# A change to a kernel

A Trainium2 kernel in raw Bass. Each change is traced through the code before it is run; then its result is given, and at the end why.

## The inputs

From the reference program:

~~~python
kernel_name = 'mk_prb_d1_jaxref_r8_9901a1'
~~~

The reference program's inputs, by name, type and shape:

~~~text
L0_attn_x: float32 [2, 512, 256]
L0_attn_Wq: float32 [256, 256]
L0_attn_Wk: float32 [256, 64]
L0_attn_Wv: float32 [256, 64]
L0_attn_Wo: float32 [256, 256]
L0_ffn_SU_ug: float32 [256]
L0_ffn_SU_dp: float32 [1024]
L0_ffn_Wscale_ug: float32 [2048]
L0_ffn_Wscale_dp: float32 [256]
L0_ffn_W_up: float32 [1024, 256]
L0_ffn_W_gate: float32 [1024, 256]
L0_ffn_W_down: float32 [256, 1024]
~~~

## The kernel

This version passes the check below. Parts that the changes do not touch are left out, as marked.

~~~python
from contextlib import ExitStack
import concourse.bass as bass
from concourse import mybir
ALU = mybir.AluOpType
ACT = mybir.ActivationFunctionType
AX = mybir.AxisListType
F32 = mybir.dt.float32
F32R = mybir.dt.float32r
BF16 = mybir.dt.bfloat16
P = 128
B, S, E = 2, 512, 256
TOK = B * S
NH, NKV = 16, 4
D = E // NH
R = NH // NKV
F = 1024
KE = E // P
KF = F // P
C = S // P
T = TOK // P
NG = B * NKV
EPS = 1e-5
SCALE = float(D) ** -0.5
MASKED = -1.0e30
Q_PART = (0, 0, 0, 1, 1, 2)
K_PART = (0, 1, 2, 0, 1, 0)
TERMS = len(Q_PART)
MAX_ROW = TERMS * D
STACK = MAX_ROW + 2
PV_ORDER = (0, 1, 3, 2)
TILES = [(b, what) for b in range(B) for what in ("kv", "q0", "q1", "f0", "f1")]
TILE_BANK = (4, 5, 6, 7, 1, 0, 2, 3, 1, 0)
STACKED = [i for i, (b, what) in enumerate(TILES) if what[0] != "f"]
TURN_BANK = ((0, 1), (2, 3))
V_BANK = (0, 2)
HAD_BANK = (2, 3, 6, 7)
OPENING = [("T", 0), ("H", 0), (0,), (1,), ("V", 0), ("T", 1), (2,), (3,), (4,), (5,), (6,), ("F", 0),
           ("F", 1), (7,), (8,), ("F", 2), (9,), ("V", 1), ("F", 3)]
AHEAD = sum(step[0] == "F" for step in OPENING)
S_UNITS = [(3, (0, 1)), (3, (2, 3)), (0, (0, 1, 2, 3)), (1, (0, 1, 2, 3)), (2, (0, 1)), (2, (2, 3))]
NS = len(S_UNITS)
MT_UNIT = 2
NT = 5
FFN = [(b, n) for b in range(B) for n in range(KF)]
EARLY = 2
H_RING = 3
SLOTS = (NG - EARLY) * NT
PAUSE = 3 * KF
GU_RING = 4
def ffn_bank(u):
    return 4 + 2 * (u % 2)
def t_bank(i):
    return 4 + 2 * (i % 2)
def split_after(slot):
    n, r = divmod(slot + 4, 3)
    return n if r == 0 and n >= 0 else None
LAST_SPLIT = max(split_after(slot) or 0 for slot in range(SLOTS))
POOL_SPLITS = 2
def block_kernel(nc, x, xT, wqkv, wgu, wd, wo, vec, cst, yT, parts_dram):
    with ExitStack() as ctx:
        def sb(name, shape, dt, c=ctx):
            return c.enter_context(nc.sbuf_tensor(name, shape, dt))
        def sem(name):
            return ctx.enter_context(nc.semaphore(name))
        q_stack = sb("q_stack", [P, B * NH, S], BF16)
        k_stack = sb("k_stack", [P, NG, S], BF16)
        v_ones = sb("v_ones", [P, B, C, NKV, 32], F32)
        cst_sb = sb("cst_sb", [P, 3, P], F32)
        ident = cst_sb[:, 0, :]
# ... lines 70 to 82 left out
        mv = sb("mv", [P, T, 2], F32)
        var_eps = sb("var_eps", [P, T], F32)
        rstd = sb("rstd", [P, T], F32)
        rowmax = sb("rowmax", [P, NG, C, R], F32)
        negmax = sb("negmax", [P, NG, C, 2, R], BF16)
        negmaxT = sb("negmaxT", [2 * R, 2, S], BF16)
        recip = sb("recip", [P, C, R], F32)
        wd_b = sb("wd_b", [P, KF, E], F32)
        h_sb = [sb("h_b0", [P, KF, S], F32), None]
        with ExitStack() as c:
            xh = sb("xh", [P, KE, TOK // 2], F32R, c)
            xl = sb("xl", [P, KE, TOK // 2], F32R, c)
            xh1 = sb("xh1", [P, KE, TOK // 2], F32R, c)
            xl1 = sb("xl1", [P, KE, TOK // 2], F32R, c)
        xh, xl = [xh, xh1], [xl, xl1]
        h_sb[1] = sb("h_b1", [P, KF, S], F32)
# ... lines 99 to 104 left out
        with ExitStack() as c:
# ... lines 106 to 114 left out
            fh = sb("fh", [P, KE, TOK], F32R, c)
            fl = sb("fl", [P, KE, TOK], F32R, c)
            silu = sb("silu", [P, 2, S], F32, c)
            up = sb("up", [P, 2, S], F32, c)
        probs = sb("probs", [P, 2, NT, 2 * S], F32)
        acc = sb("acc", [P, KE, TOK], F32)
        o_sb = sb("o_sb", [P, T, E], F32)
        with ExitStack() as c:
            oT_sb = sb("oT_sb", [P, 2, S], F32, c)
        out_sb = sb("out_sb", [P, 2, S], F32)
        h_hi = sb("h_hi", [P, H_RING, S], F32R)
        h_lo = sb("h_lo", [P, H_RING, S], F32R)
        oh = sb("oh", [P, KE, TOK], F32R)
        ol = sb("ol", [P, KE, TOK], F32R)
        wo_sb = sb("wo_sb", [P, KE, E], F32)
        wo_h = sb("wo_h", [P, KE, E], F32R)
        wo_l = sb("wo_l", [P, KE, E], F32R)
        bank = ctx.enter_context(nc.psum_tensor("bank", [P, 8, S], F32))
# ... lines 133 to 139 left out
        st_y = [sem(f"st_y{i}") for i in range(B * KE)]
# ... lines 141 to 161 left out
        negmaxT_done = sem("negmaxT_done")
# ... lines 163 to 167 left out
        w2_hi, w2_lo = sem("w2_hi"), sem("w2_lo")
        h_hi_done, h_lo_done = sem("h_hi_done"), sem("h_lo_done")
        h_used = sem("h_used")
        t_done = sem("t_done")
        exp_done = sem("exp_done")
        probs_masked = sem("probs_masked")
        pv_done = sem("pv_done")
        oT_out = sem("oT_out")
        o_turned = sem("o_turned")
        recip_done, o_done = sem("recip_done"), sem("o_done")
        acc_done = sem("acc_done")
        wo_hi, wo_lo = sem("wo_hi"), sem("wo_lo")
        ot_done = sem("ot_done")
        oh_done, ol_done = sem("oh_done"), sem("ol_done")
        attn_done = sem("attn_done")
        y_done = sem("y_done")
        block = ctx.enter_context(nc.Block())
        def toks(b):
            return slice(b * S, (b + 1) * S)
        @block.sync
        def _(sp):
            x_t = x.rearrange("(t p) e -> p t e", p=P)
            for i in range(2):
                sp.dma_start(x_sb[:, 2 * i:2 * i + 2, :], x_t[:, 2 * i:2 * i + 2, :]).then_inc(ld_x[i], 16)
            sp.dma_start(wd_b[:, :, :], wd.rearrange("(k p) n -> p k n", p=P)).then_inc(ld_wd, 16)
            sp.dma_start(wqkv_sb[:, :, :], wqkv.rearrange("(k p) n -> p k n", p=P)).then_inc(ld_wqkv, 16)
            for i in range(2, 4):
                sp.dma_start(x_sb[:, 2 * i:2 * i + 2, :], x_t[:, 2 * i:2 * i + 2, :]).then_inc(ld_x[i], 16)
            wgu_t = wgu.rearrange("(k p) n -> p k n", p=P)
            def load_gate_up(n):
                if n >= GU_RING:
                    sp.wait_ge(wgu_hi, n - GU_RING + 1)
                    sp.wait_ge(wgu_lo, n - GU_RING + 1)
                sp.dma_start(wgu_sb[:, n % GU_RING, :, :],
                             wgu_t[:, :, n * 2 * P:(n + 1) * 2 * P]).then_inc(ld_wgu[n % GU_RING], 16)
            for n in range(GU_RING):
                load_gate_up(n)
            def store_stack(j):
                b, what = TILES[STACKED[j]]
                sp.wait_ge(tile_first, STACKED[j] + 1)
                sp.wait_ge(part_m, j + 1)
                sp.wait_ge(part_l, j + 1)
                rows = slice(0, 64 if what == "kv" else P)
                sp.dma_start(parts_dram[j, rows], part[rows, j, :, :]).then_inc(st_parts[j], 16)
            def load_stack(j):
                b, what = TILES[STACKED[j]]
                sp.wait_ge(st_parts[j], 16)
                rows = slice(0, 64 if what == "kv" else P)
                src = parts_dram[j, rows].rearrange("(h d) a t -> a d h t", d=D)
                for blk in range(TERMS):
# ... lines 218 to 220 left out
                    else:
                        h0 = b * NH + int(what[1]) * NH // 2
                        dst = q_stack[blk * D:(blk + 1) * D, h0:h0 + NH // 2, :]
                        a = Q_PART[blk]
                    sp.dma_start(dst, src[a]).then_inc(ld_stack[j], 16)
            store_stack(0)
            store_stack(1)
# ... lines 228 to 240 left out
            for g in range(NG):
                sp.wait_ge(negmaxT_done, g + 1)
                for p in range(2):
                    sp.dma_start(q_stack[MAX_ROW + p:MAX_ROW + p + 1, g * R:(g + 1) * R, :],
                                 negmaxT[p * R:(p + 1) * R, g % 2, :]).then_inc(st_max[g], 16)
                if g == NG - EARLY - 1:
                    sp.wait_ge(h_done, len(FFN))
                    sp.dma_start(wo_sb[:, :, :], wo.rearrange("(k p) n -> p k n", p=P)).then_inc(ld_wo, 16)
                    sp.dma_start(acc[:, :, :], xT.rearrange("(k p) n -> p k n", p=P)).then_inc(ld_xT, 16)
            for i in range(B * KE):
                sp.wait_ge(y_done, i + 1)
                b, m = divmod(i, KE)
                sp.dma_start(yT[m * P:(m + 1) * P, toks(b)], out_sb[:, i % 2, :]).then_inc(st_y[i], 16)
            for i in range(B * KE):
                sp.wait_ge(st_y[i], 16)
        @block.gpsimd
        def _(pool):
            pool.memset(half[:, :], -0.5).then_inc(filled, 1)
            pool.wait_ge(filled, 1)
            pool.memset(v_ones[:, :, :, :, :], 1.0).then_inc(filled, 1)
            pool.wait_ge(filled, 2)
            for i in range(T // 2):
                pool.wait_ge(stat_done, 3 * (i + 1))
                pool.tensor_tensor(rstd[:, 2 * i:2 * i + 2], var_eps[:, 2 * i:2 * i + 2], half[:, :],
                                   ALU.pow).then_inc(rstd_done, 1)
                if i == 1:
                    pool.wait_ge(wqkv_hi, 1)
                    pool.wait_ge(ld_wqkv, 16)
                    pool.tensor_tensor(wqkv_l[:, :, :], wqkv_sb[:, :, :], wqkv_h[:, :, :].bitcast(F32),
                                       ALU.subtract).then_inc(wqkv_lo, 1)
            def gate_up_lo(n):
                pool.wait_ge(wgu_hi, n + 1)
                pool.wait_ge(ld_wgu[n % GU_RING], 16 * (n // GU_RING + 1))
                cols = slice(n * 2 * P, (n + 1) * 2 * P)
                pool.tensor_tensor(wgu_l[:, :, cols], wgu_sb[:, n % GU_RING, :, :],
                                   wgu_h[:, :, cols].bitcast(F32), ALU.subtract).then_inc(wgu_lo, 1)
            def hadamard_stage(s):
                src, dst = (wd_b, wd_a) if s % 2 else (wd_a, wd_b)
                if s:
                    pool.wait_ge(stage_done, 2 * s)
                else:
                    pool.wait_ge(had_out, 4)
                a = src[:, :, :].rearrange("p (u two w) n -> p two u (w n)", two=2, w=1 << s)
                o = dst[:, :, :].rearrange("p (u two w) n -> p two u (w n)", two=2, w=1 << s)
                pool.tensor_tensor(o[:, 0], a[:, 0], a[:, 1], ALU.add).then_inc(stage_done, 1)
                pool.tensor_tensor(o[:, 1], a[:, 0], a[:, 1], ALU.subtract).then_inc(stage_done, 1)
            for n in range(5):
                gate_up_lo(n)
# ... lines 289 to 292 left out
            gate_up_lo(7)
            pool.wait_ge(wgu_lo, KF)
            pool.memset(k_stack[MAX_ROW:MAX_ROW + 2, :, :], 1.0).then_inc(filled, 1)
            pool.wait_ge(filled, 3)
            hadamard_stage(2)
            pool.wait_ge(w2_hi, 1)
            pool.tensor_tensor(w2_l[:, :, :], wd_b[:, :, :], w2_h[:, :, :].bitcast(F32),
                               ALU.subtract).then_inc(w2_lo, 1)
            for u in range(KF, len(FFN)):
                b, n = FFN[u]
                pool.wait_ge(h_done, KF)
                pool.wait_ge(silu_done, u + 1)
                pool.wait_ge(up_out, u - KF + 1)
                pool.tensor_tensor(h_sb[b][:, n, :], up[:, u % 2, :], silu[:, u % 2, :],
                                   ALU.mult).then_inc(h_done, 1)
            def split_h(i):
                pool.wait_ge(h_hi_done, i + 1)
                pool.tensor_tensor(h_lo[:, i, :], h_sb[0][:, i, :], h_hi[:, i, :].bitcast(F32),
                                   ALU.subtract).then_inc(h_lo_done, 1)
            for i in range(NG * NT):
                g, k = divmod(i, NT)
                pool.wait_ge(exp_done, i + 1)
                u = probs[:, g % 2, k, :]
                if k < 2:
                    v, pattern = u.rearrange("p (h q) -> p h q", h=2)[:, :, 0:P], [[0, 2], [1, P]]
# ... lines 318 to 320 left out
                else:
                    v, pattern = u.rearrange("p (h q) -> p h q", h=4)[:, :, 0:P], [[0, 4], [1, P]]
                pool.affine_select(out=v, in_=v, pattern=pattern, compare_op=ALU.is_ge, fill=0.0, base=0,
                                   channel_multiplier=-1).then_inc(probs_masked, 1)
                n = split_after(i - EARLY * NT)
                if n in range(POOL_SPLITS):
                    split_h(n)
        @block.scalar
        def _(act):
            act.dma_start(cst_sb[:, :, :], cst.rearrange("(c p) n -> p c n", p=P)).then_inc(ld_cst, 16)
            act.dma_start(vec_sb[:, :], vec).then_inc(ld_vec, 16)
            act.wait_ge(filled, 1)
            act.activation(table_warm[:, :], half[:, 0:1], ACT.Silu)
            act.wait_ge(ld_cst, 16)
            act.copy(ident_bf[:, :], ident).then_inc(consts_cast, 1)
            act.copy(mask_bf[:, :], cst_sb[:, 2, :]).then_inc(consts_cast, 1)
            def gate_up_hi(n):
                act.wait_ge(ld_wgu[n % GU_RING], 16 * (n // GU_RING + 1))
                act.copy(wgu_h[:, :, n * 2 * P:(n + 1) * 2 * P],
                         wgu_sb[:, n % GU_RING, :, :]).then_inc(wgu_hi, 1)
            def x_hi(b, k):
                act.wait_ge(xT_done, KE * b + k + 1)
                act.copy(xh[b][:, k, :], bank[:, TURN_BANK[b][k], :]).then_inc(xh_done, 1)
            def tile_hi(i):
                b, what = TILES[i]
                act.wait_ge(tile_done, i + 1)
                ps = bank[:, TILE_BANK[i], :]
                if what[0] == "f":
                    act.copy(fh[:, int(what[1]), toks(b)], ps).then_inc(tile_first, 1)
                    return
                j = STACKED.index(i)
                if what == "kv":
                    act.copy(vT[64:P, b, :], ps[64:P, :]).then_inc(vT_done, 1)
                    act.copy(part[0:64, j, 0, :], ps[0:64, :]).then_inc(tile_first, 1)
                else:
                    act.copy(part[:, j, 0, :], ps).then_inc(tile_first, 1)
            def mid_part(i):
                if TILES[i][1][0] == "f":
                    return
                j = STACKED.index(i)
                rows = slice(0, 64 if TILES[i][1] == "kv" else P)
                act.wait_ge(tile_rest, i + 1)
                act.copy(part[rows, j, 1, :], rest[rows, j % 2, :]).then_inc(part_m, 1)
            def gate(u):
                b, n = FFN[u]
# ... lines 366 to 378 left out
            for kind, *at in OPENING:
                if kind == "T":
                    x_hi(at[0], 0)
                    x_hi(at[0], 1)
                    if at[0] == 0:
                        act.wait_ge(ld_wqkv, 16)
                        act.copy(wqkv_h[:, :, :], wqkv_sb[:, :, :]).then_inc(wqkv_hi, 1)
                    else:
                        gate_up_hi(0)
# ... lines 388 to 404 left out
            for u in range(AHEAD, len(FFN)):
# ... lines 406 to 408 left out
                if u == KF - 1:
                    act.wait_ge(stage_done, 6)
                    act.copy(w2_h[:, :, :], wd_b[:, :, :]).then_inc(w2_hi, 1)
            def exps(i):
                g, k = divmod(i, NT)
                act.wait_ge(t_done, i + 1)
                if g >= 2:
                    act.wait_ge(pv_done, C * (g - 2) + (1, 1, 3, 3, 4)[k])
                act.activation(probs[:, g % 2, k, :], bank[:, t_bank(i):t_bank(i) + 2, :], ACT.Exp,
                               scale=SCALE).then_inc(exp_done, 1)
            def split_h(i):
                b, n = divmod(i, KF)
                if i >= H_RING:
                    act.wait_ge(h_used, i - H_RING + 1)
                else:
                    act.wait_ge(h_done, len(FFN))
                act.copy(h_hi[:, i % H_RING, :], h_sb[b][:, n, :]).then_inc(h_hi_done, 1)
            act.wait_ge(wgu_lo, KF)
            for i in range(NG * NT):
                exps(i)
                slot = i - EARLY * NT
                if i == 9:
                    act.wait_ge(ld_wo, 16)
                    act.copy(wo_h[:, :, :], wo_sb[:, :, :]).then_inc(wo_hi, 1)
                if split_after(slot) is not None:
                    split_h(split_after(slot))
            def turned_hi(i):
                b, k = divmod(i, KE)
                act.wait_ge(ot_done, i + 1)
                act.copy(oh[:, k, toks(b)], bank[:, 4 + i, :]).then_inc(oh_done, 1)
            split_h(LAST_SPLIT + 1)
            turned_hi(0)
            turned_hi(1)
            for i in range(LAST_SPLIT + 2, B * KF):
                split_h(i)
            turned_hi(2)
            turned_hi(3)
        @block.vector
        def _(dve):
            def statistics(i):
                dve.wait_ge(ld_x[i], 16)
                for t in (2 * i, 2 * i + 1):
                    ins = dve.bn_stats(stats[:, t, :], x_sb[:, t, :])
                ins.then_inc(stat_done, 1)
                dve.wait_ge(stat_done, 3 * i + 1)
                for t in (2 * i, 2 * i + 1):
                    ins = dve.bn_aggr(mv[:, t, :], stats[:, t, :])
                ins.then_inc(stat_done, 1)
                dve.wait_ge(stat_done, 3 * i + 2)
                dve.tensor_scalar(var_eps[:, 2 * i:2 * i + 2], mv[:, 2 * i:2 * i + 2, 1], EPS, None,
                                  ALU.add).then_inc(stat_done, 1)
            def normalise(i):
                dve.wait_ge(rstd_done, i + 1)
                for t in (2 * i, 2 * i + 1):
                    dve.tensor_scalar(x_sb[:, t, :], x_sb[:, t, :], mv[:, t, 0:1], rstd[:, t:t + 1],
                                      ALU.subtract, ALU.mult).then_inc(norm_done, 1)
            def x_lo(b, k):
                dve.wait_ge(xh_done, KE * b + k + 1)
                dve.tensor_tensor(xl[b][:, k, :], bank[:, TURN_BANK[b][k], :], xh[b][:, k, :].bitcast(F32),
                                  ALU.subtract).then_inc(xl_done, 1)
            def tile_lo(i):
                b, what = TILES[i]
                dve.wait_ge(tile_first, i + 1)
                ps = bank[:, TILE_BANK[i], :]
                if what[0] == "f":
                    m = int(what[1])
                    dve.tensor_tensor(fl[:, m, toks(b)], ps, fh[:, m, toks(b)].bitcast(F32),
                                      ALU.subtract).then_inc(tile_rest, 1)
                    return
                j = STACKED.index(i)
# ... lines 479 to 481 left out
                dve.tensor_tensor(rest[rows, j % 2, :], ps[rows, :], part[rows, j, 0, :],
                                  ALU.subtract).then_inc(tile_rest, 1)
            def low_part(i):
                if TILES[i][1][0] == "f":
                    return
                j = STACKED.index(i)
                rows = slice(0, 64 if TILES[i][1] == "kv" else P)
                dve.wait_ge(part_m, j + 1)
                dve.tensor_tensor(part[rows, j, 2, :], rest[rows, j % 2, :], part[rows, j, 1, :],
                                  ALU.subtract).then_inc(part_l, 1)
            def v_out(b):
                dve.wait_ge(v_turned, b + 1)
                dve.wait_ge(filled, 2)
                dve.tensor_copy(v_ones[:, b, :, :, 0:D],
                                bank[:, V_BANK[b], 0:E].rearrange("p (c g d) -> p c g d", c=C, g=NKV)
                                ).then_inc(v_ready, 1)
# ... lines 498 to 509 left out
            for k in range(KE):
                for m in range(KE):
                    dve.tensor_scalar(had[:, k, m * P:(m + 1) * P], cst_sb[:, 1, :], su_ug[:, k:k + 1],
                                      -1.0 if k and m else 1.0, ALU.mult, ALU.mult).then_inc(had_ready, 1)
            dve.tensor_scalar(s_gate[:, :], s_gate_raw, 1.0 / 16, None, ALU.mult).then_inc(scales_ready, 1)
            dve.scalar_tensor_tensor(s_up[:, :], s_up_raw, 1.0 / 16, su_dp, ALU.mult,
                                     ALU.mult).then_inc(scales_ready, 1)
            dve.tensor_scalar(s_dp[:, :], s_dp_raw, 1.0 / 32, None, ALU.mult).then_inc(scales_ready, 1)
            def gated(u):
                b, n = FFN[u]
                dve.wait_ge(up_done, u + 1)
                dve.wait_ge(silu_done, u + 1)
                dve.scalar_tensor_tensor(h_sb[b][:, n, :], bank[:, ffn_bank(u) + 1, :], s_up[:, n:n + 1],
                                         silu[:, u % 2, :], ALU.mult, ALU.mult).then_inc(h_done, 1)
# ... lines 524 to 553 left out
            def turned_max(g, ps):
                if g >= 2:
                    dve.wait_ge(st_max[g - 2], 32)
                dve.tensor_copy(negmaxT[:, g % 2, :], ps.bitcast(BF16)[0:2 * R, 0:S]
                                ).then_inc(negmaxT_done, 1)
                dve.wait_ge(negmaxT_done, g + 1)
                dve.sem_inc(max_done, 1)
            def negated_max(g):
                dve.wait_ge(max_done, NS * (g + 1))
                dve.tensor_scalar(negmax[:, g, :, 0, :], rowmax[:, g, :, :], -1.0, None,
                                  ALU.mult).then_inc(negmax_done, 1)
                dve.wait_ge(negmax_done, 2 * g + 1)
                dve.scalar_tensor_tensor(negmax[:, g, :, 1, :], rowmax[:, g, :, :], -1.0,
                                         negmax[:, g, :, 0, :], ALU.mult, ALU.subtract
                                         ).then_inc(negmax_done, 1)
            for g in range(NG):
# ... lines 570 to 574 left out
                if 2 * g + AHEAD + 1 < KF:
                    gated(2 * g + AHEAD + 1)
            dve.wait_ge(s_done, NG * NS + 1)
            turned_max(NG - 1, bank[:, 1, :])
            def oT(g):
                dve.wait_ge(pv_done, C * (g + 1))
                dve.tensor_copy(oT_sb[:, g % 2, :], bank[:, 0, :]).then_inc(oT_out, 1)
            def normalised(g):
                b, kv = divmod(g, NKV)
                dve.wait_ge(o_turned, g + 1)
                v = bank[:, 1, :].rearrange("p (c r w) -> p c r w", c=C, r=R)
                dve.reciprocal(recip[:, :, :], v[:, :, :, D]).then_inc(recip_done, 1)
                dve.wait_ge(recip_done, g + 1)
                o = o_sb[:, b * C:(b + 1) * C, kv * R * D:(kv + 1) * R * D]
                dve.tensor_tensor(o.rearrange("p c (r d) -> p c r d", r=R), v[:, :, :, 0:D],
                                  recip[:, :, :].unsqueeze(3).to_broadcast([P, C, R, D]),
                                  ALU.mult).then_inc(o_done, 1)
            def split_h(i):
                b, n = divmod(i, KF)
                dve.wait_ge(h_hi_done, i + 1)
                if i == POOL_SPLITS:
                    dve.wait_ge(h_lo_done, i)
                dve.tensor_tensor(h_lo[:, i % H_RING, :], h_sb[b][:, n, :],
                                  h_hi[:, i % H_RING, :].bitcast(F32), ALU.subtract).then_inc(h_lo_done, 1)
            def add_ffn(b):
                dve.wait_ge(h_used, KF * (b + 1))
                dve.wait_ge(ld_xT, 16)
                for m in range(KE):
                    dve.scalar_tensor_tensor(acc[:, m, toks(b)], bank[:, 2 + m, :], s_dp[:, m:m + 1],
                                             acc[:, m, toks(b)], ALU.mult, ALU.add).then_inc(acc_done, 1)
            def turned_lo(i):
                b, k = divmod(i, KE)
                dve.wait_ge(oh_done, i + 1)
                dve.tensor_tensor(ol[:, k, toks(b)], bank[:, 4 + i, :], oh[:, k, toks(b)].bitcast(F32),
                                  ALU.subtract).then_inc(ol_done, 1)
            def result(i):
                b, m = divmod(i, KE)
                dve.wait_ge(attn_done, i + 1)
                dve.wait_ge(acc_done, i + 1)
                if i >= 2:
                    dve.wait_ge(st_y[i - 2], 16)
                dve.tensor_tensor(out_sb[:, i % 2, :], bank[:, 4 + i, :], acc[:, m, toks(b)],
                                  ALU.add).then_inc(y_done, 1)
            oT(0)
            dve.wait_ge(wo_hi, 1)
            dve.tensor_tensor(wo_l[:, :, :], wo_sb[:, :, :], wo_h[:, :, :].bitcast(F32),
                              ALU.subtract).then_inc(wo_lo, 1)
            for slot in range(SLOTS):
                g, k = divmod(slot + EARLY * NT, NT)
                if slot == 3:
                    normalised(0)
                if k == 3:
                    oT(g - 1)
                if slot == PAUSE - 1:
                    add_ffn(0)
                if k == 4:
                    normalised(g - 1)
                if (split_after(slot) or 0) >= POOL_SPLITS:
                    split_h(split_after(slot))
            split_h(LAST_SPLIT + 1)
            turned_lo(0)
            turned_lo(1)
            oT(NG - 1)
            split_h(LAST_SPLIT + 2)
            normalised(NG - 1)
            for i in range(LAST_SPLIT + 3, B * KF):
                split_h(i)
            turned_lo(2)
            turned_lo(3)
            result(0)
            result(1)
            add_ffn(1)
            result(2)
            result(3)
        @block.tensor
        def _(pe):
            def three_passes(out, wh, wl, vh, vl, lo_there=None):
                n = len(wh)
                for k in range(n):
                    pe.matmul(out, wh[k], vh[k], start=k == 0, stop=False)
                    pe.matmul(out, wl[k], vh[k], start=False, stop=False)
                if lo_there:
                    pe.wait_ge(*lo_there)
                for k in range(n):
                    ins = pe.matmul(out, wh[k], vl[k], start=False, stop=k == n - 1)
                return ins
            def turn_x(b):
                if b:
                    pe.wait_ge(had_out, 2)
                for pair in range(C // 2):
                    pe.wait_ge(norm_done, b * C + 2 * (pair + 1))
                    for k in range(KE):
                        for c in (2 * pair, 2 * pair + 1):
                            ins = pe.transpose(bank[:, TURN_BANK[b][k], c * P:(c + 1) * P],
                                               x_sb[:, b * C + c, k * P:(k + 1) * P], ident)
                        if pair == C // 2 - 1:
                            ins.then_inc(xT_done, 1)
# ... lines 672 to 702 left out
            def turn_v(b):
                pe.wait_ge(vT_done, b + 1)
                pe.wait_ge(*((tile_rest, 7) if b else (xl_done, KE)))
                for c in range(C):
                    ins = pe.transpose(bank[:, V_BANK[b], c * 64:(c + 1) * 64],
                                       vT[64:P, b, c * P:(c + 1) * P], ident[64:P, 64:P])
                ins.then_inc(v_turned, 1)
            def gate_or_up(u, which):
# ... lines 711 to 722 left out
                ins = three_passes(bank[:, ffn_bank(u) + which, :], [wgu_h[:, k, m] for k in ks],
                                   [wgu_l[:, k, m] for k in ks], [fh[:, k, toks(b)] for k in ks],
                                   [fl[:, k, toks(b)] for k in ks])
                ins.then_inc(up_done if which else gate_done, 1)
            def hadamard():
                pe.wait_ge(ld_wd, 16)
                for q in range(4):
                    for j in (2 * q, 2 * q + 1):
                        ins = pe.matmul(bank[:, HAD_BANK[q], (j % 2) * E:(j % 2 + 1) * E], cst_sb[:, 1, :],
                                        wd_b[:, j, :], start=True, stop=True)
                    ins.then_inc(had_made, 1)
            def turn_max(g, out):
                pe.wait_ge(negmax_done, 2 * (g + 1))
                for c in range(C):
                    ins = pe.transpose(out.bitcast(BF16)[0:2 * R, c * P:(c + 1) * P],
                                       negmax[:, g, c, :, :].rearrange("p a r -> p (a r)"), ident_bf[:, :])
                return ins
            def scores(g, k):
# ... lines 741 to 746 left out
                if k == 0:
                    pe.wait_ge(ld_stack[3 * b], 16 * TERMS)
                    pe.wait_ge(ld_stack[3 * b + 1 + kv // 2], 16 * TERMS)
                if k == MT_UNIT and g:
                    turn_max(g - 1, bank[:, 2 * (i % 2) + 1, :])
# ... lines 752 to 759 left out
            def transposed_scores(g, k):
                i = g * NT + k
                if i >= 2:
                    pe.wait_ge(exp_done, i - 1)
                else:
                    pe.wait_ge(silu_done, len(FFN))
                    pe.wait_ge(up_out, KF)
                if k == 0:
                    pe.wait_ge(st_max[g], 32)
                    pe.wait_ge(filled, 3)
                u = bank[:, t_bank(i):t_bank(i) + 2, :].rearrange("p u n -> p (u n)")
                if k < 2:
                    blocks = [(2 * k + a, 0, a * S) for a in range(2)]
                elif k < 4:
                    blocks = [(2 * (k - 2) + a, j, a * S + at) for a in range(2) for j, at in ((3, 0), (1, P))]
                else:
                    blocks = [(a, 2, a * 2 * P) for a in range(R)]
                for r, j, at in blocks:
                    ins = pe.matmul(u[:, at:at + S - j * P], k_stack[0:STACK, g, j * P:(j + 1) * P],
                                    q_stack[0:STACK, g * R + r, j * P:S], start=True, stop=True)
                ins.then_inc(t_done, 1)
            def weighted_values(g, j):
                b, kv = divmod(g, NKV)
                pe.wait_ge(probs_masked, g * NT + {0: 2, 1: 4, 3: 4, 2: 5}[j])
                if j == 0 and g:
                    pe.wait_ge(oT_out, g)
                for r in range(R):
                    unit, at = {0: (r // 2, r % 2 * S), 1: (2 + r // 2, r % 2 * S + P),
                                3: (2 + r // 2, r % 2 * S), 2: (4, r * 2 * P)}[j]
                    ins = pe.matmul(bank[32 * r:32 * (r + 1), 0, j * P:S], v_ones[:, b, j, kv, :],
                                    probs[:, g % 2, unit, at:at + S - j * P], start=j == 0, stop=j == 2,
                                    skip_group_check=True)
                ins.then_inc(pv_done, 1)
            def turn_o(g):
                pe.wait_ge(oT_out, g + 1)
                if g:
                    pe.wait_ge(o_done, g)
                for c in range(C):
                    ins = pe.transpose(bank[:, 1, c * P:(c + 1) * P], oT_sb[:, g % 2, c * P:(c + 1) * P], ident)
                ins.then_inc(o_turned, 1)
            def down():
                for b in range(B):
                    if b:
                        pe.wait_ge(acc_done, KE * b)
                    for n in range(KF):
                        i = b * KF + n
                        pe.wait_ge(h_hi_done, i + 1)
                        pe.wait_ge(h_lo_done, i + 1)
                        hi, lo = h_hi[:, i % H_RING, :], h_lo[:, i % H_RING, :]
                        for m in range(KE):
                            out, ms = bank[:, 2 + m, :], slice(m * P, (m + 1) * P)
                            pe.matmul(out, w2_h[:, n, ms], hi, start=n == 0, stop=False)
                            yield
                            pe.matmul(out, w2_l[:, n, ms], hi, start=False, stop=False)
                            yield
                            ins = pe.matmul(out, w2_h[:, n, ms], lo, start=False, stop=n == KF - 1)
                            if m == KE - 1:
                                ins.then_inc(h_used, 1)
                            yield
            def turn_attention(b):
                pe.wait_ge(o_done, NKV * (b + 1))
                pe.wait_ge(exp_done, NG * NT - 1 + b)
                for k in range(KE):
                    for c in range(C):
                        ins = pe.transpose(bank[:, 4 + KE * b + k, c * P:(c + 1) * P],
                                           o_sb[:, b * C + c, k * P:(k + 1) * P], ident)
                    ins.then_inc(ot_done, 1)
            def project_out(b):
                pe.wait_ge(ol_done, KE * (b + 1))
                pe.wait_ge(wo_lo, 1)
                ks = range(KE)
                for m in range(KE):
                    ms = slice(m * P, (m + 1) * P)
                    three_passes(bank[:, 4 + KE * b + m, :], [wo_h[:, k, ms] for k in ks],
                                 [wo_l[:, k, ms] for k in ks], [oh[:, k, toks(b)] for k in ks],
                                 [ol[:, k, toks(b)] for k in ks]).then_inc(attn_done, 1)
            pe.wait_ge(ld_cst, 16)
            for kind, *at in OPENING:
# ... lines 838 to 851 left out
            for g in range(NG):
                for k in range(NS):
# ... lines 854 to 858 left out
                    elif k < NT:
                        transposed_scores(g - (NG - EARLY), k)
            pe.wait_ge(max_done, NG * NS - 1)
            weighted_values(0, 0)
            weighted_values(0, 1)
            pe.wait_ge(max_done, NG * NS)
            turn_max(NG - 1, bank[:, 1, :]).then_inc(s_done, 1)
            weighted_values(0, 3)
            weighted_values(0, 2)
            steps = down()
            pe.wait_ge(w2_lo, 1)
            for slot in range(SLOTS):
                g, k = divmod(slot + EARLY * NT, NT)
                if slot == 3:
                    pe.wait_ge(negmaxT_done, NG)
                    turn_o(0)
                transposed_scores(g, k)
                if slot != PAUSE:
                    next(steps)
                    next(steps)
                if k == 0:
                    weighted_values(g - 1, 0)
                if k == 1:
                    weighted_values(g - 1, 1)
                if k == 2:
                    weighted_values(g - 1, 3)
                    weighted_values(g - 1, 2)
                if k == 4:
                    turn_o(g - 1)
            for _ in range(4):
                next(steps)
            turn_attention(0)
            for j in PV_ORDER:
                weighted_values(NG - 1, j)
            for _ in range(8):
                next(steps)
            turn_o(NG - 1)
            for _ in range(8):
                next(steps)
            turn_attention(1)
            project_out(0)
            for _ in steps:
                pass
            project_out(1)
def kernel(L0_attn_x, L0_attn_Wq, L0_attn_Wk, L0_attn_Wv, L0_attn_Wo, L0_ffn_SU_ug, L0_ffn_SU_dp,
           L0_ffn_Wscale_ug, L0_ffn_Wscale_dp, L0_ffn_W_up, L0_ffn_W_gate, L0_ffn_W_down):
# ... lines 905 to 907 left out
    def tiles(v):
        return np.asarray(v).reshape(-1, P).T
# ... lines 910 to 924 left out
        "vec": np.concatenate([tiles(L0_ffn_SU_ug), tiles(wscale[F:]), tiles(wscale[:F]), tiles(L0_ffn_SU_dp),
                               tiles(L0_ffn_Wscale_dp)], 1),
        "cst": constants.astype(np.float32),
    }
    arrays = {name: np.ascontiguousarray(a) for name, a in arrays.items()}
    nc = bacc.Bacc("TRN2", target_bir_lowering=False, num_devices=1)
    ins = [nc.dram_tensor(f"in_{name}", a.shape, mybir.dt.from_np(a.dtype), kind="ExternalInput").ap()
           for name, a in arrays.items()]
    out = nc.dram_tensor("out_yT", (E, TOK), F32, kind="ExternalOutput").ap()
    parts = nc.dram_tensor("parts", (6, P, 3, S), BF16, kind="Internal").ap()
    block_kernel(nc, *ins, out, parts)
    r = run_bass_kernel_spmd(nc, [{f"in_{name}": a for name, a in arrays.items()}], core_ids=[0])
    return np.ascontiguousarray(r.results[0]["out_yT"].T).reshape(B, S, E)
~~~

## The check

Each version is built for the chip and then run in the instruction-level simulator with its race detector on. The run must end, and the outputs must be finite and agree with the reference within bounds. A version can fail by a data race, a semaphore race, a deadlock, NaN or inf, wrong values, a read of memory that it has not written, or a refusal by the build. The simulator fills memory that was never written with NaN and refuses most reads of bytes that still belong to an earlier tile.

## Change 1, to the kernel above

~~~diff
--- before.py
+++ after.py
@@ -54,9 +54,12 @@
 def split_after(slot):
     n, r = divmod(slot + 4, 3)
     return n if r == 0 and n >= 0 else None
+def o_slot(slot):
+    i, r = divmod(slot - NT - 3, 2 * NT)
+    return i if r == 0 and i >= 0 else None
 LAST_SPLIT = max(split_after(slot) or 0 for slot in range(SLOTS))
 POOL_SPLITS = 2
-def block_kernel(nc, x, xT, wqkv, wgu, wd, wo, vec, cst, yT, parts_dram):
+def block_kernel(nc, x, xT, wqkv, wgu, wd, wo, vec, cst, yT, parts_dram, o_dram):
     with ExitStack() as ctx:
         def sb(name, shape, dt, c=ctx):
             return c.enter_context(nc.sbuf_tensor(name, shape, dt))
@@ -86,7 +89,6 @@
         rowmax = sb("rowmax", [P, NG, C, R], F32)
         negmax = sb("negmax", [P, NG, C, 2, R], BF16)
         negmaxT = sb("negmaxT", [2 * R, 2, S], BF16)
-        recip = sb("recip", [P, C, R], F32)
         wd_b = sb("wd_b", [P, KF, E], F32)
         h_sb = [sb("h_b0", [P, KF, S], F32), None]
         with ExitStack() as c:
@@ -118,7 +120,8 @@
             up = sb("up", [P, 2, S], F32, c)
         probs = sb("probs", [P, 2, NT, 2 * S], F32)
         acc = sb("acc", [P, KE, TOK], F32)
-        o_sb = sb("o_sb", [P, T, E], F32)
+        num = sb("num", [P, 2, S], F32)
+        den = sb("den", [P, 2, S], F32)
         with ExitStack() as c:
             oT_sb = sb("oT_sb", [P, 2, S], F32, c)
         out_sb = sb("out_sb", [P, 2, S], F32)
@@ -173,11 +176,11 @@
         probs_masked = sem("probs_masked")
         pv_done = sem("pv_done")
         oT_out = sem("oT_out")
-        o_turned = sem("o_turned")
+        st_o = [sem(f"st_o{g}") for g in range(NG)]
+        ld_o = [sem(f"ld_o{i}") for i in range(B * KE)]
         recip_done, o_done = sem("recip_done"), sem("o_done")
         acc_done = sem("acc_done")
         wo_hi, wo_lo = sem("wo_hi"), sem("wo_lo")
-        ot_done = sem("ot_done")
         oh_done, ol_done = sem("oh_done"), sem("ol_done")
         attn_done = sem("attn_done")
         y_done = sem("y_done")
@@ -247,6 +250,18 @@
                     sp.wait_ge(h_done, len(FFN))
                     sp.dma_start(wo_sb[:, :, :], wo.rearrange("(k p) n -> p k n", p=P)).then_inc(ld_wo, 16)
                     sp.dma_start(acc[:, :, :], xT.rearrange("(k p) n -> p k n", p=P)).then_inc(ld_xT, 16)
+            for g in range(NG):
+                sp.wait_ge(oT_out, g + 1)
+                sp.dma_start(o_dram[g], oT_sb[:, g % 2, :]).then_inc(st_o[g], 16)
+                if g % 2:
+                    i = g // 2
+                    sp.wait_ge(st_o[g - 1], 16)
+                    sp.wait_ge(st_o[g], 16)
+                    if i >= 2:
+                        sp.wait_ge(ol_done, i - 1)
+                    pair = o_dram[g - 1:g + 1].rearrange("g (r w d) t -> w (g r) d t", w=2, d=D)
+                    sp.dma_start(num[:, i % 2, :], pair[0]).then_inc(ld_o[i], 16)
+                    sp.dma_start(den[:, i % 2, :], pair[1]).then_inc(ld_o[i], 16)
             for i in range(B * KE):
                 sp.wait_ge(y_done, i + 1)
                 b, m = divmod(i, KE)
@@ -306,9 +321,12 @@
                 pool.tensor_tensor(h_sb[b][:, n, :], up[:, u % 2, :], silu[:, u % 2, :],
                                    ALU.mult).then_inc(h_done, 1)
             def split_h(i):
+                b, n = divmod(i, KF)
                 pool.wait_ge(h_hi_done, i + 1)
-                pool.tensor_tensor(h_lo[:, i, :], h_sb[0][:, i, :], h_hi[:, i, :].bitcast(F32),
-                                   ALU.subtract).then_inc(h_lo_done, 1)
+                if i > LAST_SPLIT:
+                    pool.wait_ge(h_lo_done, i)
+                pool.tensor_tensor(h_lo[:, i % H_RING, :], h_sb[b][:, n, :],
+                                   h_hi[:, i % H_RING, :].bitcast(F32), ALU.subtract).then_inc(h_lo_done, 1)
             for i in range(NG * NT):
                 g, k = divmod(i, NT)
                 pool.wait_ge(exp_done, i + 1)
@@ -325,6 +343,8 @@
                 n = split_after(i - EARLY * NT)
                 if n in range(POOL_SPLITS):
                     split_h(n)
+            for i in range(LAST_SPLIT + 1, B * KF):
+                split_h(i)
         @block.scalar
         def _(act):
             act.dma_start(cst_sb[:, :, :], cst.rearrange("(c p) n -> p c n", p=P)).then_inc(ld_cst, 16)
@@ -424,25 +444,23 @@
                     act.wait_ge(h_done, len(FFN))
                 act.copy(h_hi[:, i % H_RING, :], h_sb[b][:, n, :]).then_inc(h_hi_done, 1)
             act.wait_ge(wgu_lo, KF)
+            def attention_hi(i):
+                b, k = divmod(i, KE)
+                act.wait_ge(o_done, i + 1)
+                act.copy(oh[:, k, toks(b)], num[:, i % 2, :]).then_inc(oh_done, 1)
             for i in range(NG * NT):
                 exps(i)
                 slot = i - EARLY * NT
-                if i == 9:
+                if i == EARLY * NT - 1:
                     act.wait_ge(ld_wo, 16)
                     act.copy(wo_h[:, :, :], wo_sb[:, :, :]).then_inc(wo_hi, 1)
                 if split_after(slot) is not None:
                     split_h(split_after(slot))
-            def turned_hi(i):
-                b, k = divmod(i, KE)
-                act.wait_ge(ot_done, i + 1)
-                act.copy(oh[:, k, toks(b)], bank[:, 4 + i, :]).then_inc(oh_done, 1)
-            split_h(LAST_SPLIT + 1)
-            turned_hi(0)
-            turned_hi(1)
-            for i in range(LAST_SPLIT + 2, B * KF):
+                if o_slot(slot + 1) is not None:
+                    attention_hi(o_slot(slot + 1))
+            for i in range(LAST_SPLIT + 1, B * KF):
                 split_h(i)
-            turned_hi(2)
-            turned_hi(3)
+            attention_hi(B * KE - 1)
         @block.vector
         def _(dve):
             def statistics(i):
@@ -578,16 +596,14 @@
             turned_max(NG - 1, bank[:, 1, :])
             def oT(g):
                 dve.wait_ge(pv_done, C * (g + 1))
-                dve.tensor_copy(oT_sb[:, g % 2, :], bank[:, 0, :]).then_inc(oT_out, 1)
-            def normalised(g):
-                b, kv = divmod(g, NKV)
-                dve.wait_ge(o_turned, g + 1)
-                v = bank[:, 1, :].rearrange("p (c r w) -> p c r w", c=C, r=R)
-                dve.reciprocal(recip[:, :, :], v[:, :, :, D]).then_inc(recip_done, 1)
-                dve.wait_ge(recip_done, g + 1)
-                o = o_sb[:, b * C:(b + 1) * C, kv * R * D:(kv + 1) * R * D]
-                dve.tensor_tensor(o.rearrange("p c (r d) -> p c r d", r=R), v[:, :, :, 0:D],
-                                  recip[:, :, :].unsqueeze(3).to_broadcast([P, C, R, D]),
+                if g >= 2:
+                    dve.wait_ge(st_o[g - 2], 16)
+                dve.tensor_copy(oT_sb[:, g % 2, :], bank[:, g % 2, :]).then_inc(oT_out, 1)
+            def divided(i):
+                dve.wait_ge(ld_o[i], 32)
+                dve.reciprocal(den[:, i % 2, :], den[:, i % 2, :]).then_inc(recip_done, 1)
+                dve.wait_ge(recip_done, i + 1)
+                dve.tensor_tensor(num[:, i % 2, :], num[:, i % 2, :], den[:, i % 2, :],
                                   ALU.mult).then_inc(o_done, 1)
             def split_h(i):
                 b, n = divmod(i, KF)
@@ -602,10 +618,10 @@
                 for m in range(KE):
                     dve.scalar_tensor_tensor(acc[:, m, toks(b)], bank[:, 2 + m, :], s_dp[:, m:m + 1],
                                              acc[:, m, toks(b)], ALU.mult, ALU.add).then_inc(acc_done, 1)
-            def turned_lo(i):
+            def attention_lo(i):
                 b, k = divmod(i, KE)
                 dve.wait_ge(oh_done, i + 1)
-                dve.tensor_tensor(ol[:, k, toks(b)], bank[:, 4 + i, :], oh[:, k, toks(b)].bitcast(F32),
+                dve.tensor_tensor(ol[:, k, toks(b)], num[:, i % 2, :], oh[:, k, toks(b)].bitcast(F32),
                                   ALU.subtract).then_inc(ol_done, 1)
             def result(i):
                 b, m = divmod(i, KE)
@@ -621,28 +637,22 @@
                               ALU.subtract).then_inc(wo_lo, 1)
             for slot in range(SLOTS):
                 g, k = divmod(slot + EARLY * NT, NT)
-                if slot == 3:
-                    normalised(0)
                 if k == 3:
                     oT(g - 1)
                 if slot == PAUSE - 1:
                     add_ffn(0)
-                if k == 4:
-                    normalised(g - 1)
+                if o_slot(slot) is not None:
+                    divided(o_slot(slot))
+                if o_slot(slot - 2) is not None:
+                    attention_lo(o_slot(slot - 2))
                 if (split_after(slot) or 0) >= POOL_SPLITS:
                     split_h(split_after(slot))
-            split_h(LAST_SPLIT + 1)
-            turned_lo(0)
-            turned_lo(1)
             oT(NG - 1)
-            split_h(LAST_SPLIT + 2)
-            normalised(NG - 1)
-            for i in range(LAST_SPLIT + 3, B * KF):
-                split_h(i)
-            turned_lo(2)
-            turned_lo(3)
+            attention_lo(B * KE - 2)
             result(0)
             result(1)
+            divided(B * KE - 1)
+            attention_lo(B * KE - 1)
             add_ffn(1)
             result(2)
             result(3)
@@ -781,22 +791,15 @@
             def weighted_values(g, j):
                 b, kv = divmod(g, NKV)
                 pe.wait_ge(probs_masked, g * NT + {0: 2, 1: 4, 3: 4, 2: 5}[j])
-                if j == 0 and g:
-                    pe.wait_ge(oT_out, g)
+                if j == 0 and g >= 2:
+                    pe.wait_ge(oT_out, g - 1)
                 for r in range(R):
                     unit, at = {0: (r // 2, r % 2 * S), 1: (2 + r // 2, r % 2 * S + P),
                                 3: (2 + r // 2, r % 2 * S), 2: (4, r * 2 * P)}[j]
-                    ins = pe.matmul(bank[32 * r:32 * (r + 1), 0, j * P:S], v_ones[:, b, j, kv, :],
+                    ins = pe.matmul(bank[32 * r:32 * (r + 1), g % 2, j * P:S], v_ones[:, b, j, kv, :],
                                     probs[:, g % 2, unit, at:at + S - j * P], start=j == 0, stop=j == 2,
                                     skip_group_check=True)
                 ins.then_inc(pv_done, 1)
-            def turn_o(g):
-                pe.wait_ge(oT_out, g + 1)
-                if g:
-                    pe.wait_ge(o_done, g)
-                for c in range(C):
-                    ins = pe.transpose(bank[:, 1, c * P:(c + 1) * P], oT_sb[:, g % 2, c * P:(c + 1) * P], ident)
-                ins.then_inc(o_turned, 1)
             def down():
                 for b in range(B):
                     if b:
@@ -816,16 +819,9 @@
                             if m == KE - 1:
                                 ins.then_inc(h_used, 1)
                             yield
-            def turn_attention(b):
-                pe.wait_ge(o_done, NKV * (b + 1))
-                pe.wait_ge(exp_done, NG * NT - 1 + b)
-                for k in range(KE):
-                    for c in range(C):
-                        ins = pe.transpose(bank[:, 4 + KE * b + k, c * P:(c + 1) * P],
-                                           o_sb[:, b * C + c, k * P:(k + 1) * P], ident)
-                    ins.then_inc(ot_done, 1)
             def project_out(b):
                 pe.wait_ge(ol_done, KE * (b + 1))
+                pe.wait_ge(exp_done, NG * NT - 1 + b)
                 pe.wait_ge(wo_lo, 1)
                 ks = range(KE)
                 for m in range(KE):
@@ -869,13 +865,12 @@
             pe.wait_ge(w2_lo, 1)
             for slot in range(SLOTS):
                 g, k = divmod(slot + EARLY * NT, NT)
-                if slot == 3:
-                    pe.wait_ge(negmaxT_done, NG)
-                    turn_o(0)
                 transposed_scores(g, k)
                 if slot != PAUSE:
                     next(steps)
                     next(steps)
+                if slot == 0:
+                    pe.wait_ge(negmaxT_done, NG)
                 if k == 0:
                     weighted_values(g - 1, 0)
                 if k == 1:
@@ -883,19 +878,13 @@
                 if k == 2:
                     weighted_values(g - 1, 3)
                     weighted_values(g - 1, 2)
-                if k == 4:
-                    turn_o(g - 1)
-            for _ in range(4):
-                next(steps)
-            turn_attention(0)
-            for j in PV_ORDER:
+            next(steps)
+            next(steps)
+            for j in PV_ORDER[:-1]:
                 weighted_values(NG - 1, j)
-            for _ in range(8):
-                next(steps)
-            turn_o(NG - 1)
-            for _ in range(8):
-                next(steps)
-            turn_attention(1)
+            next(steps)
+            next(steps)
+            weighted_values(NG - 1, PV_ORDER[-1])
             project_out(0)
             for _ in steps:
                 pass
@@ -932,6 +921,7 @@
            for name, a in arrays.items()]
     out = nc.dram_tensor("out_yT", (E, TOK), F32, kind="ExternalOutput").ap()
     parts = nc.dram_tensor("parts", (6, P, 3, S), BF16, kind="Internal").ap()
-    block_kernel(nc, *ins, out, parts)
+    o_parts = nc.dram_tensor("o_parts", (NG, P, S), F32, kind="Internal").ap()
+    block_kernel(nc, *ins, out, parts, o_parts)
     r = run_bass_kernel_spmd(nc, [{f"in_{name}": a for name, a in arrays.items()}], core_ids=[0])
     return np.ascontiguousarray(r.results[0]["out_yT"].T).reshape(B, S, E)
~~~

### Trace

**Step 1. Hunks in order.**
- `o_slot` is new, and `block_kernel` takes `o_dram`.
- `recip` (64 B) goes. `o_sb` (8·256·4 = 8192 B) is replaced by `num` and `den` (4096 B each). `oT_sb` keeps its own `ExitStack`, and `out_sb` follows it.
- Semaphores: `o_turned` and `ot_done` go; `st_o[8]` and `ld_o[4]` arrive.
- sync: stores `oT_sb` to `o_dram[g]`, then loads `num` and `den` per pair of groups.
- gpsimd: `split_h` becomes general and takes splits 12..15.
- scalar: `attention_hi` reads `num`, placed by `o_slot(slot + 1)`.
- vector: `oT` reads `bank[g % 2]` and waits on `st_o[g-2]`. `divided` and `attention_lo` are new, and the tail is reordered.
- tensor: `weighted_values` uses bank `g % 2`. `turn_o` and `turn_attention` go, `project_out` gains the `exp_done` wait, and the tail is reordered.
- host: the DRAM tensor `o_parts` (8, 128, 512).

**Step 2. Constants.** SLOTS = 30, PAUSE = 24, and `split_after(29)` = 33/3 = 11, so LAST_SPLIT = 11. `o_slot` gives 0, 1, 2 at slots 8, 18, 28. ACT therefore runs `attention_hi(0..2)` at slots 7, 17, 27. DVE runs `divided(0..2)` at 8, 18, 28 and `attention_lo(0,1)` at 10, 20. Index 2 would fall at slot 30, and `attention_lo(B * KE - 2)` after the loop covers it.

**Step 3. Space.** The total shrinks by 64 B. Every buffer after `recip` moves by the same amount, and `num`+`den` occupy what `o_sb` occupied.

**Step 4. Layout through DRAM.** `v_ones` has 32 columns: D = 16 values, then 16 ones. Row 32r+16w+d of a group is a value for w=0 and the softmax sum for w=1. In the pair view the g stride is 128·S and the r stride 32·S, with r counting 4, so `(g r)` merges. Partition 64g+16r+d matches feature kv·64+r·16+d, and i = 2b+k matches `divmod(i, KE)`. The load's sides are [8, 16, 512] and [128, 512], with equal counts and the partition as dim 0 of the SBUF side. Values are right.

**Step 5. PSUM banks 0 and 1.** Can `weighted_values(1, 0)` overwrite the turned maximum in bank 1? `pe.wait_ge(negmaxT_done, NG)` at slot 0 precedes it. Group g waits `oT_out, g - 1`, so `oT(g-2)` has read the same bank: g=2 waits 1, g=7 waits 6. `oT(1)` reads bank 1 while PE writes bank 0, which are different banks. `start=j == 0` covers all 512 columns of each quadrant first.

**Step 6. Banks 4 to 7.** `project_out(0)` writes banks 4 and 5 after `exp_done` 39, so exp 38 has read them. `project_out(1)` waits for 40, so exp 39 has read 6 and 7. No conflict there.

**Step 7. Is there a cycle at slot 7?** ACT holds in `attention_hi(0)` after exps(17), waiting `o_done` 1. DVE at slot 8 first does `oT(2)`, needing `pv_done` 12 from PE slot 7. That PE slot needs `exp_done` 16 and `probs_masked` 15, both available. `oT(2)` waits `st_o[0]`; `divided(0)` waits `ld_o[0]` at 32, which needs only `oT(1)` from slot 3. At slot 27, `oT(6)` needs `pv_done` 28 from PE slot 27, which needs `exp_done` 36; ACT has reached 38. No cycle.

**Step 8. Tail progress.** The loop consumes 58 steps (0..57), and two more finish row 9, giving `h_used` 10, which ACT's split 12 wants. Steps 60 and 61 need `h_lo_done` 11, given by DVE at slot 26. Pool's split 12 waits `h_lo_done` 12 from DVE slot 29. `project_out(0)` needs `ol_done` 2 from slot 20. `divided(3)` needs nothing later from PE. The tail drains.

**Step 9. Reuse of `num` and `den`.** sync waits `ol_done, i - 1` before loading pair i ≥ 2: i=2 waits 1, i=3 waits 2. `attention_lo(i-2)` follows both the ACT read (through `oh_done`) and the `den` read of `divided(i-2)`, so the overwrite is ordered. In `divided`, the multiply waits `recip_done, i + 1` for the in-place reciprocal.

**Step 10. Reuse of `oT_sb` inside the loop.** Its readers are now DMA stores instead of PE transposes. `oT(g)` waits `st_o[g - 2]`: `oT(6)` waits `st_o[4]` and `oT(7)` waits `st_o[5]`. So far every overwrite under this name is ordered.

**Step 11. Who else owns those bytes?** `with ExitStack() as c: oT_sb = sb("oT_sb", [P, 2, S], F32, c)` releases 4096 B per partition, and the next line allocates `out_sb` as [P, 2, S] F32. `out_sb[:, 0]` is `oT_sb[:, 0]`, and `out_sb[:, 1]` is `oT_sb[:, 1]`. DVE writes them in `result(i)`.

**Step 12. Are the last stores finished before `result`?** Store 6 reads half 0 and store 7 reads half 1. DVE's tail is `oT(7)`, `attention_lo(2)`, `result(0)`, `result(1)`, then `divided(3)`.
- `oT(7)` waits `pv_done` 32 and `st_o[5]`.
- `attention_lo(2)` waits `oh_done` 3, from ACT after `o_done` 3, from `divided(2)`, which reaches only `ld_o[2]`: stores 4 and 5.
- `result(0)` waits `attn_done` 1 and `acc_done` 1; `result(1)` waits 2 and 2. `attn_done` comes from `project_out(0)`, which waits `ol_done` 2, `exp_done` 39 and `wo_lo`.
- PE's `weighted_values(7, ...)` waits `oT_out` 6 and `probs_masked`, neither tied to store 6 or 7.

The only waits on `st_o[6]` and `st_o[7]` are on sync at g=7. They reach DVE through `ld_o[3]`, first waited in `divided(B * KE - 1)`, which stands after both results. `oT_out` 8 says only that the copy was written, not that the DMA has read it.

**Step 13. Did the removed code close it?** Before, the reader was `turn_o(7)`. DVE waited `o_turned` 8 in `normalised(NG - 1)` before `result(0)`. That wait was removed, and nothing replaces it for stores 6 and 7. Store 7 needs `st_o[7]` before `result(1)`, and the Trainium skill's DMA page puts a DMA's completion in its full semaphore count, which DVE does not watch here.

**Step 14. Weighing.** The layout, PSUM turns, counts and tail progress hold. The fault is DVE writing `out_sb[:, 0, :]` and `out_sb[:, 1, :]` over bytes that the stores of groups 6 and 7 read, with no ordering path. Store 7 is the tighter pair in time. Late stores could also corrupt values, but the unordered access exists on every schedule. The forecast is a data race on SBUF.

Verdict before the run: it fails with a data race (chance of passing: 5 in 100).

### Result

The version failed with a data race.

~~~text
RaceCondition: Single-core race (core 0)
WRITE(out_sb) without proper synchronization with prior op READ(oT_sb) that updates st_o6 to 16, but this WRITE only waited on st_o6 >= 0. The prior op is SDMA packets on HWDGE queue of SP (qSPDynamicHW) engines 0,1,2,3,4,5,6,7,8,9,10,11,12,13,14,15 (#86 on engine 0).
Prior Instruction I-193 :  SP DMACopy wait:S[oT_out]>=7 out=[dt.float32@o_parts_set+393216:[[512, 128], [1, 512]]] in=[dt.float32@oT_sb_set:[[1024, 128], [1, 512]]] queue=qSPDynamicHW mode=Copy oob_is_err=True cce_op=AluOpType.bypass single_packet=False ant_dge_precooked=True  update:S[st_o6]+=16
Current Instruction I-1064 : DVE TensorTensor wait:S[acc_done]>=1 out=[dt.float32@out_sb_set:[[1024, 128], [1, 512]]] in=[dt.float32@bank_set+2048:[[4096, 128], [1, 512]], dt.float32@acc_set:[[2048, 128], [1, 512]]] op=AluOpType.add  update:S[y_done]++1
~~~

## Trying a fix

Step 12 found it: I-193 is store 6, whose st_o6 reaches 16 after reading oT_sb half 0; I-1064, waiting only on acc_done, is result(0) on the aliased out_sb. Each first result must wait for its half's store, st_o[6] or st_o[7]; separate buffers would need 4096 bytes more.

~~~diff
--- before.py
+++ after.py
@@ -630,4 +630,6 @@
                 if i >= 2:
                     dve.wait_ge(st_y[i - 2], 16)
+                else:
+                    dve.wait_ge(st_o[NG - 2 + i], 16)
                 dve.tensor_tensor(out_sb[:, i % 2, :], bank[:, 4 + i, :], acc[:, m, toks(b)],
                                   ALU.add).then_inc(y_done, 1)
~~~

result(0) waits for store 6 and result(1) for store 7, the full count of 16 each, so both halves have been read first. Both stores need only oT(6) and oT(7), earlier on DVE, and sync issues store 7 before its ol_done 2 wait, met at slot 20; no cycle appears. Space and counts are unchanged. What remains is a second fault hidden behind the stopped run, perhaps in left-out lines or in the values. Chance of passing: 90 in 100.

The patched version passed the check.

The run confirms that the two waits remove the reported race and add no deadlock or second fault in the simulator; the patched version was not run on a chip. The patch cures the fault: each wait names the store that reads the half about to be overwritten. It gives up only the overlap of `result(0)` and `result(1)` with those stores. The 4096 bytes of the alternative are per partition. The stores need more than `oT(6)` and `oT(7)`: sync reaches store 6 only after its waits for stores 0 to 5 and for `ol_done` 1, which DVE gives at slot 10, so there is still no cycle.

## Why change 1 failed

A waiting engine knows that a DMA has finished with its source at its semaphore's full count, as the Trainium skill's page on DMA has it. An engine's first write over those bytes, under any tensor's name, must therefore be ordered after the DMA's read, and a wait for that count, directly or through other waits, gives that order.

In the passing kernel the reader was a PE transpose, and `normalised(NG - 1)` waited for `o_turned` 8 before `result(0)`. A chip has no ordering either, so a late store could send result values to `o_dram`; whether the timing would hit is not run.

The trace in hindsight. The forecast was right. Step 11 decided it by asking who else owns the bytes of `oT_sb`, and step 12 by following the waits in front of `result(0)`. The message settles the overlap and the missing order for store 6. Store 7 against `result(1)` follows from the same code, but the message does not name it, and no run tested its wait alone. The patched version's pass also supports the conclusions on layout, banks and tail progress in steps 4 to 10, in the simulator. Step 7 puts `oT(6)` at slot 27, which is where ACT holds; on DVE it runs at slot 28, and the conclusion of the step stands. Step 14's remark that store 7 is the tighter pair in time was not measured.

To carry over. When a buffer's reader changes, as here from an engine instruction to a DMA store, look for later tensors allocated over its bytes. Check that their first writes are ordered, directly or through other waits, after the last reads, which for a store a wait for its full semaphore count gives; checking only the writers under the old name is not enough.
